# A change to a kernel

A Trainium2 kernel in raw Bass. Each change is traced through the code before it is run; then its result is given, and at the end why.

## The inputs

From the reference program:

~~~python
kernel_name = 'mk_conv_seq_d4_conv_nhwc256_r4_2fbc25'
~~~

The reference program's inputs, by name, type and shape:

~~~text
x: float32 [8, 16, 16, 64]
L0_conv_wq: float32 [64, 8]
L0_conv_bq: float32 [8]
L0_conv_wk: float32 [64, 8]
L0_conv_bk: float32 [8]
L0_conv_wv: float32 [64, 64]
L0_conv_bv: float32 [64]
L1_conv_gn_scale: float32 [64]
L1_conv_gn_bias: float32 [64]
L1_conv_Wq: float32 [64, 64]
L1_conv_bq: float32 [64]
L1_conv_Wk: float32 [64, 64]
L1_conv_bk: float32 [64]
L1_conv_Wv: float32 [64, 64]
L1_conv_bv: float32 [64]
L1_conv_Wo: float32 [64, 64]
L1_conv_bo: float32 [64]
L2_conv_in_proj_w: float32 [192, 64]
L2_conv_in_proj_b: float32 [192]
L2_conv_out_w: float32 [64, 64]
L2_conv_out_b: float32 [64]
L2_conv_w1: float32 [256, 64]
L2_conv_b1: float32 [256]
L2_conv_w2: float32 [64, 256]
L2_conv_b2: float32 [64]
L2_conv_g1: float32 [64]
L2_conv_beta1: float32 [64]
L2_conv_g2: float32 [64]
L2_conv_beta2: float32 [64]
L3_conv_w1: float32 [1, 1, 64, 128]
L3_conv_b1: float32 [128]
L3_conv_g1: float32 [128]
L3_conv_be1: float32 [128]
L3_conv_m1: float32 [128]
L3_conv_v1: float32 [128]
L3_conv_w2: float32 [3, 3, 4, 128]
L3_conv_b2: float32 [128]
L3_conv_g2: float32 [128]
L3_conv_be2: float32 [128]
L3_conv_m2: float32 [128]
L3_conv_v2: float32 [128]
L3_conv_w3: float32 [1, 1, 128, 64]
L3_conv_b3: float32 [64]
~~~

## The kernel

This version passes the check below. Parts that the changes do not touch are left out, as marked.

~~~python
from contextlib import ExitStack
import concourse.bass as bass
from concourse import mybir
F32 = mybir.dt.float32
F32R = mybir.dt.float32r
ALU = mybir.AluOpType
ACT = mybir.ActivationFunctionType
AX = mybir.AxisListType
IMAGES, SIDE, CH = 8, 16, 64
TOK = SIDE * SIDE
PAIRS = IMAGES // 2
GROUPS = PAIRS // 2
BLK = TOK // 128
RC = CH // 8
HEADS, HD = 8, 8
DFF = 256
FH = DFF // 128
CM = 128
PAD = SIDE + 2
HEX_RUNS = [[(-1, 0), (0, 0), (1, 0)], [(0, -1), (0, 1)], [(1, -1), (-1, 1)]]
NB = sum(len(run) for run in HEX_RUNS)
EPS_GN, EPS_LN, EPS_BN = 1e-6, 1e-5, 1e-3
# ... lines 23 to 27 left out
COL = {"L0_conv_bq": 0, "L0_conv_bk": 1}
# ... lines 29 to 32 left out
COLS = COL["L2_conv_b1"] + FH
STRIPS, CONV_BLOCKS = 4, CM // 32
PACKS = {
    "p0": [("wqk0", 128), ("wv0_bd", 128), ("vcol", COLS), ("ident", 128)],
    "p1": [("wq1_bd", 128), ("wk1_bd", 128), ("wv1T_bd", 128), ("wo1_bd", 128), ("pairavg", 128),
           ("centre", 128), ("pairdiff", 128)],
    "p2": [("inT_bd", 3 * 128), ("outw_bd", 128), ("w1T", DFF), ("w2", DFF),
           ("mean64", 128), ("head_sum", 48), ("c1", 2 * CM), ("ctap", CONV_BLOCKS * 3 * 32), ("c3", CH)],
}
def pack_width(pack):
    return sum(n for _, n in PACKS[pack])
def build(nc, t, out):
    ctx = ExitStack()
    with ctx:
        def sb(name, *shape):
            return ctx.enter_context(nc.sbuf_tensor(name, list(shape), F32))
        def sem(name):
            return ctx.enter_context(nc.semaphore(name))
        low = [ctx.enter_context(nc.psum_tensor(f"bank{i}", [128, 512], F32)) for i in range(6)]
        duo = ctx.enter_context(nc.psum_tensor("duo", [128, 1024], F32))
        bank = [b[:, :] for b in low] + [duo[:, 0:512], duo[:, 512:1024]]
        S_BANK = bank[0:3]
        T_BANK = bank[3:5]
        O_BANK = bank[5]
        W_BANK = bank[6:8]
        CAST_BANKS = [(bank[0], bank[1]), (bank[2], bank[3])]
        D_BANK = bank[4:6]
        head_cast = sb("head_cast", 128, 2 * PAIRS, 128)
        head_cast_r = ctx.enter_context(nc.sbuf_tensor("head_cast_r", [128, 2 * PAIRS, 128], F32R))
# ... lines 62 to 65 left out
        packed = {p: sb(p, 128, pack_width(p)) for p in PACKS}
        table = {}
        for p, parts in PACKS.items():
            at = 0
            for name, n in parts:
                table[name] = packed[p][:, at:at + n]
                at += n
        vcol, ident, centre = table["vcol"], table["ident"], table["centre"]
        inT = table["inT_bd"].rearrange("p (k m) -> p k m", k=3)
        head_sum = table["head_sum"]
        c1 = table["c1"].rearrange("p (i m) -> p i m", i=2)
        ctap = table["ctap"].rearrange("p (r t m) -> p r t m", r=CONV_BLOCKS, t=3)
        wvo1 = sb("wvo1", 128, 128)
        outc = sb("outc", 128, 128)
        w2c = sb("w2c", 128, FH, CH)
        cb = sb("cb", 128, 3)
        qb8 = sb("qb8", 128, 1)
        bnv = sb("bnv", 128, 2)
        bnr = sb("bnr", 128, 2)
        bninv = sb("bninv", 128, 2)
        c1s = sb("c1s", 128, 2, CM)
        ctaps = sb("ctaps", 128, CONV_BLOCKS, 3, 32)
        bnsh = sb("bnsh", 128, 2)
        xT = sb("xT", 128, PAIRS, TOK)
        q0 = sb("q0", 128, GROUPS, TOK)
        kz0 = sb("kz0", 128, IMAGES, TOK)
        v0 = sb("v0", 128, PAIRS * BLK, 128)
# ... lines 93 to 118 left out
        att = sb("att", 128, 2, NB, 64)
        att_hi = ctx.enter_context(nc.sbuf_tensor("att_hi", [128, 2, NB, 64], F32R))
        att_lo = ctx.enter_context(nc.sbuf_tensor("att_lo", [128, 2, NB, 64], F32R))
        avsum = sb("avsum", 128, 2, NB // 2, TOK)
        w1_hi = ctx.enter_context(nc.sbuf_tensor("w1_hi", [128, DFF], F32R))
        w1_lo = ctx.enter_context(nc.sbuf_tensor("w1_lo", [128, DFF], F32R))
        x1s = ctx.enter_context(nc.sbuf_tensor("x1s", [128, GROUPS, 2, 512], F32R))
        sq = sb("sq", 128, 2, 512)
        lnv = sb("lnv", 128, 2, 512)
        rstd = sb("rstd", 128, 2, 512)
        xhat = sb("xhat", 128, 2, 512)
        x1 = sb("x1", 128, GROUPS, 512)
        x2 = yT[:, :, :].rearrange("p (g j) n -> p g (j n)", g=GROUPS)
        ffh = sb("ffh", 128, 2, FH, 2, 512)
        strips = sb("strips", 128, 2, CONV_BLOCKS, 2, PAD, SIDE)
        products = [qkprod[:, 0, :, :], qkprod[:, 1, :, :]] + [
            ffh[:, i, :, :, :].rearrange("p a b c -> p (a b c)")[:, 0:NB * TOK]
            .rearrange("p (k n) -> p k n", k=NB) for i in range(2)]
        c2out = ffh[:, 0, :, :, :]
        fin = xT[:, :, :].rearrange("p (g j) n -> p g (j n)", g=GROUPS)
        x_in = [sem(f"x_in{j}") for j in range(PAIRS)]
        tables_in = {p: sem(f"{p}_in") for p in PACKS}
# ... lines 141 to 168 left out
        att_f32, att_upper, att_lower = sem("att_f32"), sem("att_upper"), sem("att_lower")
        cast_ps, avprod_sb, avsum_sb = sem("cast_ps"), sem("avprod_sb"), sem("avsum_sb")
        av_used = sem("av_used")
        d_ps, sq_sb, var_ps = sem("d_ps"), sem("sq_sb"), sem("var_ps")
        lnv_sb, rstd_sb = sem("lnv_sb"), sem("rstd_sb")
        xhat_sb, ln_out = sem("xhat_sb"), sem("ln_out")
        w1_split, x1_upper, x1_lower = sem("w1_split"), sem("x1_upper"), sem("x1_lower")
        ff_ps, ff_act, ff_dve = sem("ff_ps"), sem("ff_act"), sem("ff_dve")
        c1_ps, c1_sb, c2_ps, c2_sb = sem("c1_ps"), sem("c1_sb"), sem("c2_ps"), sem("c2_sb")
        shifted = sem("shifted")
        bn_ready, bnrow_ps, taps_ready = sem("bn_ready"), sem("bnrow_ps"), sem("taps_ready")
        c3_ps, fin_sb = sem("c3_ps"), sem("fin_sb")
        def col(name, k=0):
            r = COL[name] + k
            return vcol[:, r:r + 1]
        def hexview(buf, j, run, rows=SIDE, row0=0):
            (q0, r0), (q1_, r1_) = run[0], run[1]
            step = (r1_ - r0) * PAD + (q1_ - q0)
            base = buf[:, j, 1 + r0 + row0:1 + r0 + row0 + rows, 1 + q0:1 + q0 + SIDE]
            a = [list(x) for x in base.ap]
            return bass.AP(tensor=base.tensor, offset=base.offset,
                           ap=[a[0], [step, len(run)]] + a[1:])
        def rep(ap, n):
            a = [list(x) for x in ap.ap]
            return bass.AP(tensor=ap.tensor, offset=ap.offset, ap=[a[0], [0, n]] + a[1:])
        def key_product(engine, j, r):
            k0, n = RUN_START[r], len(HEX_RUNS[r])
            return engine.tensor_tensor(
                products[j][:, k0:k0 + n, :].rearrange("p k (a b) -> p k a b", b=SIDE),
                rep(q2[:, j, :].rearrange("p (a b) -> p a b", b=SIDE), n),
                hexview(k2, j, HEX_RUNS[r]), ALU.mult)
        block = ctx.enter_context(nc.Block())
        NATT = 2 * IMAGES
        SLOTS = NATT + 3
        QK2_SLOTS, V2_SLOTS = (13, 15, 17, 18), (14, 16, 17, 18)
        L0_BANKS = [(bank[6], bank[7], bank[5]), (bank[3], bank[4], bank[2])]
        OUT_BANK = [O_BANK] * (NATT // 2 - 1) + [T_BANK[0]]
        PROJ2 = [(bank[6], bank[7], bank[6])] * 2 + [(bank[1], bank[2], bank[0])] * 2
        POOL_RUNS = [(0, 2), (0, 2), (2,), (2,)]
        RUN_START = [0, 3, 5]
        UNITS = [(0, 0), (1, 0), (0, 1), (1, 1), (2, 0), (2, 1), (3, 0), (3, 1)]
        LAST_UNIT = [3, 4, 6, 8]
        def flat(ap):
            return ap.rearrange("p a b -> p (a b)")
        def shift(engine, c, r, s):
            d, f = (slice(1, SIDE), slice(0, SIDE - 1)) if s == 0 else (slice(0, SIDE - 1), slice(1, SIDE))
            return engine.tensor_copy(strips[32 * s:32 * s + 32, c % 2, r, :, 1:1 + SIDE, d],
                                      strips[32:64, c % 2, r, :, 1:1 + SIDE, f])
        @block.sync
        def _(sp):
            xd = t["xT"].rearrange("p (j n) -> p j n", j=PAIRS)
            for j in (0, 1):
                sp.dma_start(xT[:, j, :], xd[:, j, :]).then_inc(x_in[j], 16)
            for j in (2, 3):
                sp.dma_start(xT[:, j, :], xd[:, j, :]).then_inc(x_in[j], 16)
            sp.dma_start(packed["p2"][:, :], t["p2"]).then_inc(tables_in["p2"], 16)
            for gr in range(GROUPS):
                sp.wait_ge(fin_sb, gr + 1)
                sp.dma_start(out[:, 512 * gr:512 * gr + 512], fin[:, gr, :]).then_inc(stored, 16)
            sp.wait_ge(stored, 16 * GROUPS)
        @block.gpsimd
        def _(pool):
# ... lines 231 to 239 left out
            g.memset(epsgn[:, :], 0.0).then_inc(pool_step, 1)
            pool.wait_ge(pool_step, 5)
            g.memset(epsgn[:, 1:2], EPS_GN).then_inc(eps_ready, 1)
            v = head_cast[:, :, :].rearrange("p u (a b) -> p u a b", b=HD)
            g.affine_select(out=v, in_=v, compare_op=ALU.not_equal, fill=1.0, base=0,
                            pattern=[[-16, 2 * PAIRS], [-1, 16], [0, HD]], channel_multiplier=1)\
                .then_inc(consts, 1)
            pool.wait_ge(tables_in["p0"], 16)
            for buf, k in ((k2, 1), (v2, 2)):
                for h in range(GROUPS):
                    g.tensor_scalar(buf[:, 2 * h:2 * h + 2, :, :].rearrange("p a b c -> p (a b c)"),
                                    zeros[:, :], col("in_proj_b", k), None, ALU.add).then_inc(kv2_border, 1)
            pool.wait_ge(bn_ready, 1)
            g.tensor_tensor(bnr[:, :], bnv[:, :], minus_half[:, 0:2], ALU.pow).then_inc(bn_ready, 1)
            for j in range(PAIRS):
                pool.wait_ge(gvar_ready, j + 1)
                g.tensor_tensor(grs[:, j:j + 1], gvar[:, j:j + 1], minus_half[:, 0:1], ALU.pow)\
                    .then_inc(grs_ready, 1)
            for j in range(PAIRS):
                pool.wait_ge(q2_sb, j + 1)
                pool.wait_ge(k2_sb, j + 1)
                for r in POOL_RUNS[j]:
                    ins = key_product(g, j, r)
                ins.then_inc(prod_pool, 1)
            for m, (j, c) in enumerate(UNITS):
                pool.wait_ge(avprod_sb, m + 1)
                if j >= 2 and c == 0:
                    pool.wait_ge(av_used, j - 1)
                total, terms = [b.rearrange("p k (h c n) -> p k h c n", h=2, c=2)[:, :, :, c, :]
                                for b in (avsum[:, j % 2, :, :], products[j])]
# ... lines 270 to 272 left out
        def _(act):
            s = nc.scalar
            for p in ("p0", "p1"):
                act.dma_start(packed[p][:, :], t[p]).then_inc(tables_in[p], 16)
            s.preload_act_table_set("natural_log_exp_and_others")
            act.wait_ge(tables_in["p0"], 16)
            s.activation(qb8[:, :], col("L1_conv_bq"), ACT.Copy, scale=CH ** -0.5).then_inc(qb8_ready, 1)
            act.wait_ge(zeroed, 1)
            def keys_queries0(gr):
                act.wait_ge(qk0_ps, gr + 1)
                qb, kb, _ = L0_BANKS[gr]
                s.activation(q0[:, gr, :], qb[:, 0:TOK], ACT.Relu, bias=col("L0_conv_bq")).then_inc(q0_sb, 1)
                for n in range(2):
                    h = slice(32 * n, 32 * n + 32)
                    s.activation(kz0[h, 4 * gr + n, :], kb[h, 0:TOK], ACT.Relu,
                                 bias=col("L0_conv_bk")[h]).then_inc(kz0_act, 1)
            keys_queries0(0)
            def exps(n):
                act.wait_ge(max_ready, n + 1)
                if n >= 3:
                    act.wait_ge(norm_done, BLK * (n - 2))
                for b in range(BLK):
                    s.activation(prob[:, n % 3, b, :], S_BANK[n % 3][:, b * TOK:(b + 1) * TOK], ACT.Exp,
                                 bias=nmax[:, n, b:b + 1], accum_out=rsum[:, n, b:b + 1]).then_inc(exp_done, 1)
            def copy_probT(n):
                act.wait_ge(probT_ps, n + 1)
                if n >= 4:
                    act.wait_ge(pv_ps, n // 2 - 1)
                s.activation(flat(probT[:, n % 4, :, :]), T_BANK[n % 2], ACT.Copy).then_inc(probT_sb, 1)
            def keys_queries1(j):
                if j == 0:
                    act.wait_ge(qb8_ready, 1)
                    act.wait_ge(zeroed, 2)
                act.wait_ge(qkv1_ps, 3 * j + 1)
                s.activation(q1[:, j, :], W_BANK[0][:, 0:TOK], ACT.Identity, bias=qb8[:, :],
                             scale=CH ** -0.5).then_inc(q1_sb, 1)
                act.wait_ge(qkv1_ps, 3 * j + 2)
                for i in range(2):
                    h = slice(64 * i, 64 * i + 64)
                    s.activation(kz1[h, 2 * j + i, :], W_BANK[1][h, 0:TOK], ACT.Identity,
                                 bias=col("L1_conv_bk")[h]).then_inc(k1_sb, 1)
            def values1(j):
                act.wait_ge(qkv1_ps, 3 * j + 3)
                s.activation(flat(v1[:, 2 * j:2 * j + 2, :]), W_BANK[0][:, 0:TOK], ACT.Copy).then_inc(v1_sb, 1)
            def keys_queries2(j):
                act.wait_ge(kv2_border, 4)
                act.wait_ge(qkv2_ps, 3 * j + 1)
                s.activation(q2[:, j, :], PROJ2[j][0][:, 0:TOK], ACT.Identity, bias=col("in_proj_b", 0))\
                    .then_inc(q2_sb, 1)
                act.wait_ge(qkv2_ps, 3 * j + 2)
                s.activation(k2[:, j, 1:1 + SIDE, 1:1 + SIDE],
                             PROJ2[j][1][:, 0:TOK].rearrange("p (a b) -> p a b", b=SIDE),
                             ACT.Identity, bias=col("in_proj_b", 1)).then_inc(k2_sb, 1)
            def values2(j):
                act.wait_ge(qkv2_ps, 3 * j + 3)
                s.activation(v2[:, j, 1:1 + SIDE, 1:1 + SIDE],
                             PROJ2[j][2][:, 0:TOK].rearrange("p (a b) -> p a b", b=SIDE),
                             ACT.Identity, bias=col("in_proj_b", 2)).then_inc(v2_sb, 1)
            for n in range(SLOTS):
                if n < NATT:
                    exps(n)
                if n == 0:
                    keys_queries0(1)
                if n in (6, 8, 10, 12):
                    keys_queries1(n // 2 - 3)
                if n in (7, 9, 11, 13):
                    values1((n - 7) // 2)
                if 2 <= n <= NATT:
                    copy_probT(n - 2)
                if n == NATT:
                    copy_probT(n - 1)
                if n in QK2_SLOTS:
                    keys_queries2(QK2_SLOTS.index(n))
                if n in V2_SLOTS:
                    values2(V2_SLOTS.index(n))
            for c in range(2):
                act.wait_ge(hex_shift, c + 1)
                s.activation(flat(sexp[:, c, :, :]), flat(sexp[:, c, :, :]), ACT.Exp,
                             scale=float(HD) ** -0.5).then_inc(hex_exp, 1)
                act.wait_ge(att_f32, c + 1)
                s.activation(flat(att_hi[:, c, :, :]), flat(att[:, c, :, :]), ACT.Copy).then_inc(att_upper, 1)
            def squares(n):
                if n < 2:
                    act.wait_ge(av_used, 2 * n + 2)
                else:
                    act.wait_ge(d_ps, n - 1)
                    act.wait_ge(var_ps, n - 1)
                s.activation(sq[:, n % 2, :], D_BANK[n % 2], ACT.Square, bias=cb[:, n // 2:n // 2 + 1])\
                    .then_inc(sq_sb, 1)
            def inverse_std(n):
                act.wait_ge(var_ps, n + 1)
                s.activation(lnv[:, n % 2, :], bank[6], ACT.Ln, bias=epsln[:, :]).then_inc(lnv_sb, 1)
                act.wait_ge(lnv_sb, n + 1)
                if n >= 2:
                    act.wait_ge(xhat_sb, n - 1)
                s.activation(rstd[:, n % 2, :], lnv[:, n % 2, :], ACT.Exp, scale=-0.5).then_inc(rstd_sb, 1)
            def upper_inputs(gr):
                act.wait_ge(xhat_sb, gr + 1)
                for i in range(2):
                    h = slice(64 * i, 64 * i + 64)
                    s.activation(x1s[h, gr, i, :], xhat[h, gr, :], ACT.Identity, bias=col("L2_conv_beta1")[h],
                                 scale=col("L2_conv_g1")[h]).then_inc(x1_upper, 1)
            def relu_ff(gr):
                for h in range(FH):
                    act.wait_ge(ff_ps, 2 * FH * gr + h + 1)
                    s.activation(ffh[:, gr, h, 0, :], bank[h], ACT.Relu,
                                 bias=col("L2_conv_b1", h)).then_inc(ff_act, 1)
            def conv1_out(c):
                act.wait_ge(c1_ps, c + 1)
                if c == 0:
                    act.wait_ge(bn_ready, 3)
                    act.wait_ge(zeroed, 3)
                if c >= 2:
                    act.wait_ge(c2_ps, c - 1)
                for r in range(CONV_BLOCKS):
                    h = slice(32 * r, 32 * r + 32)
                    s.activation(strips[32:64, c % 2, r, :, 1:1 + SIDE, :],
                                 bank[c][h, :].rearrange("p (j a b) -> p j a b", j=2, b=SIDE),
                                 ACT.Relu, bias=bnsh[h, 0:1]).then_inc(c1_sb, 1)
            def conv2_out(c):
                act.wait_ge(c2_ps, c + 1)
                s.activation(c2out[:, c // 2, c % 2, :], bank[7 - c % 2], ACT.Relu,
                             bias=bnsh[:, 1:2]).then_inc(c2_sb, 1)
            squares(0)
            inverse_std(0)
            upper_inputs(0)
            squares(1)
            relu_ff(0)
            inverse_std(1)
            upper_inputs(1)
            squares(2)
            relu_ff(1)
            inverse_std(2)
            squares(3)
            conv1_out(0)
            inverse_std(3)
            conv1_out(1)
            conv2_out(0)
            conv1_out(2)
            conv1_out(3)
            conv2_out(1)
            conv2_out(2)
            conv2_out(3)
        @block.vector
        def _(dve):
            v = nc.vector
            step = [0]
            def done(ins):
                step[0] += 1
                ins.then_inc(dve_step, 1)
                dve.wait_ge(dve_step, step[0])
            dve.wait_ge(tables_in["p0"], 16)
            dve.wait_ge(zeroed, 1)
            def keys_values0(gr):
                dve.wait_ge(qk0_ps, gr + 1)
                for n in range(2, 4):
                    h = slice(32 * n, 32 * n + 32)
                    v.tensor_scalar(kz0[h, 4 * gr + n, :], L0_BANKS[gr][1][h, 0:TOK],
                                    col("L0_conv_bk")[h], 0.0, ALU.add, ALU.max).then_inc(kz0_dve, 1)
                dve.wait_ge(v0_ps, gr + 1)
                v.tensor_copy(flat(v0[:, 4 * gr:4 * gr + 4, :]), L0_BANKS[gr][2]).then_inc(v0_sb, 1)
            keys_values0(0)
            def maxes(n):
                dve.wait_ge(scores_ps, n + 1)
                v.tensor_reduce(nmax[:, n, :], S_BANK[n % 3].rearrange("p (b m) -> p b m", b=BLK),
                                AX.X, ALU.max, negate=True).then_inc(max_ready, 1)
            def normalise(n):
                dve.wait_ge(exp_done, BLK * (n + 1))
                done(v.reciprocal(rrec[:, n, :], rsum[:, n, :]))
                if n >= 2:
                    dve.wait_ge(probT_ps, n - 1)
                for b in range(BLK):
                    v.tensor_scalar(probn[:, n % 2, b, :], prob[:, n % 3, b, :], rrec[:, n, b:b + 1], None,
                                    ALU.mult).then_inc(norm_done, 1)
            def residual(p):
                j = p % PAIRS
                dve.wait_ge(pv_ps, p + 1)
                bias, src, dst = (col("L0_conv_bv"), xT, yT) if p < PAIRS else (cb[:, 2:3], yT, zT)
                v.scalar_tensor_tensor(out=dst[:, j, :], in0=OUT_BANK[p][:, 0:TOK], scalar=bias, in1=src[:, j, :],
                                       op0=ALU.add, op1=ALU.add).then_inc(attn_out, 1)
            def stats(j):
                dve.wait_ge(attn_out, j + 1)
                done(v.bn_stats(bnst[:, j, :], yT[:, j, :]))
                v.bn_aggr(mv[:, j, :], bnst[:, j, :]).then_inc(stats_sb, 1)
            def group_variance(j):
                dve.wait_ge(gstats_ps, j + 1)
                dve.wait_ge(eps_ready, 1)
                v.tensor_tensor(gmv[:, j, :], O_BANK[:, 0:3], epsgn[:, :], ALU.add).then_inc(gstats_sb, 1)
                dve.wait_ge(gstats_sb, j + 1)
                v.scalar_tensor_tensor(out=gvar[:, j:j + 1], in0=gmv[:, j, 2:3], scalar=gmv[:, j, 2:3],
                                       in1=gmv[:, j, 1:2], op0=ALU.mult, op1=ALU.add).then_inc(gvar_ready, 1)
            def group_norm(j):
                dve.wait_ge(grs_ready, j + 1)
                done(v.tensor_scalar(gsc[:, j:j + 1], grs[:, j:j + 1], col("L1_conv_gn_scale"), None, ALU.mult))
                done(v.scalar_tensor_tensor(out=gbi[:, j:j + 1], in0=gmv[:, j, 0:1], scalar=gsc[:, j:j + 1],
                                            in1=col("L1_conv_gn_bias"), op0=ALU.mult, op1=ALU.subtract))
                v.tensor_scalar(hT[:, j, :], yT[:, j, :], gsc[:, j:j + 1], gbi[:, j:j + 1],
                                ALU.mult, ALU.subtract).then_inc(h_ready, 1)
            def prepared():
                dve.wait_ge(prep_ps, 1)
                v.tensor_copy(wvo1[:, :], W_BANK[0][:, 0:128])
                v.tensor_copy(outc[:, :], W_BANK[0][:, 128:256])
                v.tensor_copy(flat(w2c[:, :, :]), W_BANK[0][:, 256:384])
                v.tensor_copy(cb[:, 0:2], W_BANK[0][:, 384:386])
                v.tensor_tensor(cb[:, 2:3], W_BANK[0][:, 386:387], col("L1_conv_bo"), ALU.add)\
                    .then_inc(prep_sb, 1)
            def batch_norm_variances():
                for k, nm in enumerate(("L3_conv_v1", "L3_conv_v2")):
                    ins = v.tensor_scalar(bnv[:, k:k + 1], col(nm), EPS_BN, None, ALU.add)
                ins.then_inc(bn_ready, 1)
            def batch_norm():
                dve.wait_ge(bn_ready, 2)
                for k, (gm, b, mn, be) in enumerate((("L3_conv_g1", "L3_conv_b1", "L3_conv_m1", "L3_conv_be1"),
                                                     ("L3_conv_g2", "L3_conv_b2", "L3_conv_m2", "L3_conv_be2"))):
                    v.tensor_tensor(bnv[:, k:k + 1], col(b), col(mn), ALU.subtract)
                    done(v.tensor_tensor(bninv[:, k:k + 1], bnr[:, k:k + 1], col(gm), ALU.mult))
                    ins = v.scalar_tensor_tensor(out=bnsh[:, k:k + 1], in0=bnv[:, k:k + 1],
                                                 scalar=bninv[:, k:k + 1], in1=col(be),
                                                 op0=ALU.mult, op1=ALU.add)
                ins.then_inc(bn_ready, 1)
            def key_products(j):
                dve.wait_ge(q2_sb, j + 1)
                dve.wait_ge(k2_sb, j + 1)
                for r in range(len(HEX_RUNS)):
                    if r not in POOL_RUNS[j]:
                        ins = key_product(v, j, r)
                ins.then_inc(prod_dve, 1)
            for n in range(SLOTS):
# ... lines 501 to 524 left out
                if n == 4:
                    v.tensor_copy(w1_hi[:, :], table["w1T"]).then_inc(w1_split, 1)
                if n == SLOTS - 1:
                    dve.wait_ge(w1_split, 1)
                    v.tensor_tensor(w1_lo[:, :], table["w1T"], w1_hi[:, :].bitcast(F32), ALU.subtract)\
                        .then_inc(w1_split, 1)
                    v.tensor_copy(flat(head_cast_r[:, :, :]), flat(head_cast[:, :, :])).then_inc(cast_r, 1)
            dve.wait_ge(hexs_ps, GROUPS)
            sc = duo[:, 0:NB * 128].rearrange("p (k c n) -> p c k n", k=NB, c=2)
            def maxima(c):
                return v.tensor_reduce(smax[:, c, :], sc[:, c, :, :].rearrange("p k n -> p n k"), AX.X, ALU.max)
            def less_maxima(c):
                v.tensor_tensor(sexp[:, c, :, :], sc[:, c, :, :], rep(smax[:, c, :], NB),
                                ALU.subtract).then_inc(hex_shift, 1)
            def sums(c):
                dve.wait_ge(hex_exp, c + 1)
                done(v.tensor_reduce(ssum[:, c, :], sexp[:, c, :, :].rearrange("p k n -> p n k"), AX.X, ALU.add))
            def weights(c):
                done(v.reciprocal(ssum[:, c, :], ssum[:, c, :]))
                v.tensor_tensor(att[:, c, :, :], sexp[:, c, :, :], rep(ssum[:, c, :], NB), ALU.mult)\
                    .then_inc(att_f32, 1)
            def lower_halves(c):
                dve.wait_ge(att_upper, c + 1)
                v.tensor_tensor(att_lo[:, c, :, :], att[:, c, :, :], att_hi[:, c, :, :].bitcast(F32),
                                ALU.subtract).then_inc(att_lower, 1)
            def weighted_values(m):
                j, c = UNITS[m]
                dve.wait_ge(cast_ps, m + 1)
                for h in range(2):
                    k0 = 0
                    src = CAST_BANKS[m % 2][h][:, 0:NB * 64].rearrange("p (k a b) -> p k a b", k=NB, b=SIDE)
                    for run in HEX_RUNS:
                        k1 = k0 + len(run)
                        ins = v.tensor_tensor(
                            products[j][:, k0:k1, 128 * h + 64 * c:128 * h + 64 * c + 64]
                            .rearrange("p k (a b) -> p k a b", b=SIDE),
                            src[:, k0:k1, :, :], hexview(v2, j, run, SIDE // 4, SIDE // 2 * h + SIDE // 4 * c),
                            ALU.mult)
                        k0 = k1
                ins.then_inc(avprod_sb, 1)
            done(maxima(0))
            less_maxima(0)
            done(maxima(1))
            sums(0)
            weights(0)
# ... lines 570 to 572 left out
            weights(1)
            weighted_values(0)
            lower_halves(1)
            for m in range(1, 2 * PAIRS):
                weighted_values(m)
            dve.wait_ge(bnrow_ps, 1)
            for i in range(2):
                v.tensor_tensor(c1s[:, i, :], c1[:, i, :], bank[7][:, 0:128], ALU.mult)
            v.tensor_tensor(ctaps[:, :, :, :], ctap,
                            rep(bank[7][:, 128:256], 3).rearrange("p t (r m) -> p r t m", m=32), ALU.mult)\
                .then_inc(taps_ready, 1)
            def layer_norm(n):
                gr = n % 2
                dst, gain, shift = ((x1, "L2_conv_g1", "L2_conv_beta1") if n < 2
                                    else (x2, "L2_conv_g2", "L2_conv_beta2"))
                dve.wait_ge(rstd_sb, n + 1)
                v.scalar_tensor_tensor(out=xhat[:, gr, :], in0=D_BANK[gr], scalar=cb[:, n // 2:n // 2 + 1],
                                       in1=rstd[:, gr, :], op0=ALU.add, op1=ALU.mult).then_inc(xhat_sb, 1)
                dve.wait_ge(xhat_sb, n + 1)
                v.tensor_scalar(dst[:, gr, :], xhat[:, gr, :], col(gain), col(shift), ALU.mult, ALU.add)\
                    .then_inc(ln_out, 1)
            def lower_inputs(gr):
                dve.wait_ge(ln_out, gr + 1)
                for i in range(2):
                    h, other = slice(64 * i, 64 * i + 64), slice(64 - 64 * i, 128 - 64 * i)
                    dve.wait_ge(x1_upper, 2 * gr + i + 1)
                    v.tensor_tensor(x1s[other, gr, i, :], x1[h, gr, :], x1s[h, gr, i, :].bitcast(F32),
                                    ALU.subtract).then_inc(x1_lower, 1)
            def relu_ff(gr):
                for h in range(FH):
                    dve.wait_ge(ff_ps, 2 * FH * gr + FH + h + 1)
                    v.tensor_scalar(ffh[:, gr, h, 1, :], bank[FH + h], col("L2_conv_b1", h), 0.0,
                                    ALU.add, ALU.max).then_inc(ff_dve, 1)
            def shifts(c):
                if c >= 2:
                    dve.wait_ge(c2_ps, c - 1)
                for r in range(CONV_BLOCKS):
                    dve.wait_ge(c1_sb, CONV_BLOCKS * c + r + 1)
                    shift(v, c, r, 0)
                    shift(v, c, r, 2).then_inc(shifted, 1)
            def finish(gr):
                dve.wait_ge(c3_ps, gr + 1)
                v.tensor_scalar(fin[:, gr, :], D_BANK[gr], col("L3_conv_b3"), 0.0, ALU.add, ALU.max)\
                    .then_inc(fin_sb, 1)
            layer_norm(0)
            lower_inputs(0)
            relu_ff(0)
            layer_norm(1)
            lower_inputs(1)
            relu_ff(1)
            layer_norm(2)
            shifts(0)
            layer_norm(3)
            shifts(1)
            shifts(2)
            shifts(3)
            finish(0)
            finish(1)
        @block.tensor
        def _(pe):
            mm = nc.tensor.matmul
            pe.wait_ge(tables_in["p0"], 16)
            def project0(gr):
                v_bank = L0_BANKS[gr][2]
                for j in range(2):
                    pe.wait_ge(x_in[2 * gr + j], 16)
                    for n in range(2):
                        ins = mm(L0_BANKS[gr][n][64 * j:64 * j + 64, 0:TOK],
                                 table["wqk0"][:, 64 * n:64 * n + 64], xT[:, 2 * gr + j, :],
                                 start=True, stop=True)
# ... lines 643 to 699 left out
            def prepare():
                pe.wait_ge(tables_in["p1"], 16)
                pe.wait_ge(tables_in["p2"], 16)
                pe.wait_ge(q0_sb, 1)
                b = W_BANK[0]
# ... lines 705 to 709 left out
                for k, name in enumerate(("L2_conv_out_b", "L2_conv_b2")):
                    mm(b[:, 384 + k:385 + k], centre, col(name), start=True, stop=True)
                mm(b[:, 386:387], table["wo1_bd"], col("L1_conv_bv"), start=True, stop=True).then_inc(prep_ps, 1)
            def group_stats(j):
                pe.wait_ge(stats_sb, j + 1)
                mm(O_BANK[:, 0:2], table["pairavg"], mv[:, j, :], start=True, stop=True)
                mm(O_BANK[:, 2:3], table["pairdiff"], mv[:, j, 0:1], start=True, stop=True)\
                    .then_inc(gstats_ps, 1)
            def project1(j):
                pe.wait_ge(h_ready, j + 1)
                if j == 0:
                    pe.wait_ge(prep_sb, 1)
                    pe.wait_ge(kz0_act, 2)
                    pe.wait_ge(kz0_dve, 2)
                else:
                    pe.wait_ge(v1_sb, j)
                mm(W_BANK[0][:, 0:TOK], table["wq1_bd"], hT[:, j, :], start=True, stop=True).then_inc(qkv1_ps, 1)
                if j:
                    pe.wait_ge(k1_sb, 2 * j)
                mm(W_BANK[1][:, 0:TOK], table["wk1_bd"], hT[:, j, :], start=True, stop=True).then_inc(qkv1_ps, 1)
            def project1_values(j):
                pe.wait_ge(q1_sb, j + 1)
                for b in range(BLK):
                    ins = mm(W_BANK[0][:, b * 128:b * 128 + 128],
                             hT[:, j, b * 128:b * 128 + 128], wvo1[:, :], start=True, stop=True)
                ins.then_inc(qkv1_ps, 1)
            def project2(j, k):
# ... lines 737 to 751 left out
                if k == 2 and j == 3:
                    pe.wait_ge(v2_sb, 3)
                mm(PROJ2[j][k][:, 0:TOK], inT[:, k, :], zT[:, j, :], start=True, stop=True).then_inc(qkv2_ps, 1)
            def head_sums(gr):
                if gr == 0:
# ... lines 757 to 814 left out
            def centre_input(gr):
                pe.wait_ge(attn_out, 2 * PAIRS)
                pe.wait_ge(probT_sb, NATT)
                mm(D_BANK[gr], centre, zT[:, 2 * gr:2 * gr + 2, :].rearrange("p a b -> p (a b)"),
                   start=True, stop=False)
            def out_single(j):
                o = D_BANK[j // 2][:, TOK * (j % 2):TOK * (j % 2) + TOK]
                pe.wait_ge(avprod_sb, LAST_UNIT[j])
                mm(o, outc[:, :], products[j][:, NB - 1, :], start=False, stop=False)
            def out_sums(j):
                o = D_BANK[j // 2][:, TOK * (j % 2):TOK * (j % 2) + TOK]
                pe.wait_ge(avsum_sb, LAST_UNIT[j])
                for k in range(NB // 2):
                    ins = mm(o, outc[:, :], avsum[:, j % 2, k, :], start=False,
                             stop=j % 2 == 1 and k == NB // 2 - 1)
                ins.then_inc(av_used, 1)
            def batch_norm_rows():
                pe.wait_ge(bn_ready, 3)
                pe.wait_ge(hex_shift, 2)
                for k in range(2):
                    b = bninv[:, k:k + 1]
                    column = bass.AP(tensor=b.tensor, offset=b.offset, ap=[list(b.ap[0]), [0, 128]])
                    ins = mm(bank[7][:, 128 * k:128 * k + 128], column, ident, start=True, stop=True)
                ins.then_inc(bnrow_ps, 1)
            def variance(n):
                pe.wait_ge(sq_sb, n + 1)
                if n:
                    pe.wait_ge(lnv_sb, n)
                mm(bank[6], table["mean64"], sq[:, n % 2, :], start=True, stop=True).then_inc(var_ps, 1)
            def feed_forward1(gr):
                pe.wait_ge(w1_split, 2)
                for i in range(2):
                    pe.wait_ge(x1_lower, 2 * gr + i + 1)
                    for h in range(FH):
                        if gr:
                            pe.wait_ge(ff_act if i == 0 else ff_dve, h + 1)
                        for w in (w1_hi, w1_lo):
                            ins = mm(bank[FH * i + h], w[:, 128 * h:128 * h + 128], x1s[:, gr, i, :],
                                     start=w is w1_hi, stop=w is w1_lo)
                        ins.then_inc(ff_ps, 1)
            def feed_forward2(gr):
                mm(D_BANK[gr], centre, x1[:, gr, :], start=True, stop=False)
                for h in range(FH):
                    pe.wait_ge(ff_act, 2 * gr + h + 1)
                    pe.wait_ge(ff_dve, 2 * gr + h + 1)
                    for i in range(2):
                        ins = mm(D_BANK[gr][64 * i:64 * i + 64, :], w2c[:, h, :], ffh[:, gr, h, i, :],
                                 start=False, stop=h == FH - 1)
                ins.then_inc(d_ps, 1)
            def conv1(c):
                gr, i = c // 2, c % 2
                pe.wait_ge(ln_out, 3 + gr)
                if c == 0:
                    pe.wait_ge(taps_ready, 1)
                    pe.wait_ge(ff_act, 4)
                    pe.wait_ge(ff_dve, 4)
                mm(bank[c], c1s[:, i, :], x2[:, gr, :], start=True, stop=True).then_inc(c1_ps, 1)
            def conv2(c):
                pe.wait_ge(shifted, CONV_BLOCKS * (c + 1))
                if c == 1:
                    pe.wait_ge(lnv_sb, 4)
                if c >= 2:
                    pe.wait_ge(c2_sb, c - 1)
                for ty in range(3):
                    for r in range(CONV_BLOCKS):
                        ins = mm(bank[7 - c % 2][32 * r:32 * r + 32, :], ctaps[:, r, ty, :],
                                 strips[:, c % 2, r, :, ty:ty + SIDE, :], start=ty == 0, stop=ty == 2)
                ins.then_inc(c2_ps, 1)
            def residual(gr):
                pe.wait_ge(ln_out, 3 + gr)
                mm(D_BANK[gr], ident, x2[:, gr, :], start=True, stop=False)
            def conv3(gr):
                for i in range(2):
                    pe.wait_ge(c2_sb, 2 * gr + i + 1)
                    ins = mm(D_BANK[gr][64 * i:64 * i + 64, :], table["c3"], c2out[:, gr, i, :],
                             start=False, stop=True)
                ins.then_inc(c3_ps, 1)
            centre_input(0)
# ... lines 893 to 905 left out
            out_sums(1)
            out_single(2)
            out_single(3)
            variance(0)
            out_sums(2)
            out_sums(3)
            feed_forward1(0)
            variance(1)
            feed_forward2(0)
            feed_forward1(1)
            variance(2)
            feed_forward2(1)
            conv1(0)
            variance(3)
            conv1(1)
            residual(0)
# ... lines 922 to 930 left out
_OUT = "out_dram"
def packed_inputs(inputs):
    import numpy as np
    f = {k: np.asarray(v) for k, v in inputs.items()}
    part = {name: np.zeros((128, n), np.float32) for p in PACKS.values() for name, n in p}
    def diagonal(name, w):
        part[name][0:64, 0:64] = w
        part[name][64:128, 64:128] = w
# ... lines 939 to 948 left out
    for k in range(3):
        b = f["L2_conv_in_proj_b"][CH * k:CH * k + CH]
        part["vcol"][:, COL["in_proj_b"] + k] = np.concatenate([b, b])
    for h in range(FH):
        part["vcol"][:, COL["L2_conv_b1"] + h] = f["L2_conv_b1"][128 * h:128 * h + 128]
    diagonal("wv0_bd", f["L0_conv_wv"])
    diagonal("wq1_bd", f["L1_conv_Wq"])
# ... lines 956 to 958 left out
    diagonal("outw_bd", f["L2_conv_out_w"])
    for k in range(3):
        w = f["L2_conv_in_proj_w"][CH * k:CH * k + CH].T
        for i in range(2):
            part["inT_bd"][64 * i:64 * i + 64, 128 * k + 64 * i:128 * k + 64 * i + 64] = w
    part["w1T"][:, :] = np.concatenate([f["L2_conv_w1"].T] * 2)
    for i in range(2):
        part["c1"][64 * i:64 * i + 64, CM * i:CM * i + CM] = f["L3_conv_w1"][0, 0]
    part["w2"][0:CH, :] = f["L2_conv_w2"]
    part["c3"][:, :] = f["L3_conv_w3"][0, 0]
    for r in range(CONV_BLOCKS):
        for ty in range(3):
            for tx in range(3):
                for g in range(8):
                    at = 32 * (3 * r + ty) + 4 * g
                    m = 32 * r + 4 * g
                    part["ctap"][32 * tx + 4 * g:32 * tx + 4 * g + 4, at:at + 4] = \
                        f["L3_conv_w2"][ty, tx, :, m:m + 4]
    eye = np.eye(128, dtype=np.float32)
    part["ident"][:, :] = eye
    part["pairavg"][:, :] = np.kron(np.eye(64), np.full((2, 2), 0.5))
    part["pairdiff"][:, :] = np.kron(np.eye(64), np.array([[0.5, -0.5], [-0.5, 0.5]]))
    part["mean64"][:, :] = np.kron(np.eye(2), np.full((64, 64), 1.0 / CH))
# ... lines 982 to 987 left out
def kernel(**inputs):
# ... lines 989 to 993 left out
    aps = {name: nc.dram_tensor(f"in_{name}", a.shape, F32, kind="ExternalInput").ap()
           for name, a in arrays.items()}
    out = nc.dram_tensor(_OUT, (128, PAIRS * TOK), F32, kind="ExternalOutput").ap()
# ... lines 997 to 1001 left out
~~~

## The check

Each version is built for the chip and then run in the instruction-level simulator with its race detector on. The run must end, and the outputs must be finite and agree with the reference within bounds. A version can fail by a data race, a semaphore race, a deadlock, NaN or inf, wrong values, a read of memory that it has not written, or a refusal by the build. The simulator fills memory that was never written with NaN and refuses most reads of bytes that still belong to an earlier tile. The race detector takes semaphore waits and drains, with what follows from them, as order. Queue order serves between TensorE's matmuls and transposes, except in the row-tile case below; on another engine it does not order a compute instruction's write after an earlier compute instruction's read, whatever the distance. It also counts as data races, when nothing orders them, two engines on one PSUM bank and 32-partition quadrant, reads included; two matmuls from different row tiles of one tiling mode into one bank and quadrant; and two Pool instructions in which different Q7 cores both read or both write the same 16 partitions, the cores being counted from each operand's start partition. A wait on an engine's compute instruction covers its earlier compute instructions. Most reads of SBUF or PSUM bytes last written under another tensor's name are refused, padding included.

## Change 1, to the kernel above

~~~diff
--- before.py
+++ after.py
@@ -37,7 +37,7 @@
     "p1": [("wq1_bd", 128), ("wk1_bd", 128), ("wv1T_bd", 128), ("wo1_bd", 128), ("pairavg", 128),
            ("centre", 128), ("pairdiff", 128)],
     "p2": [("inT_bd", 3 * 128), ("outw_bd", 128), ("w1T", DFF), ("w2", DFF),
-           ("mean64", 128), ("head_sum", 48), ("c1", 2 * CM), ("ctap", CONV_BLOCKS * 3 * 32), ("c3", CH)],
+           ("mean64", 128), ("head_sum", 48), ("c1", CM), ("ctap", CONV_BLOCKS * 3 * 32), ("c3", CH)],
 }
 def pack_width(pack):
     return sum(n for _, n in PACKS[pack])
@@ -73,7 +73,7 @@
         vcol, ident, centre = table["vcol"], table["ident"], table["centre"]
         inT = table["inT_bd"].rearrange("p (k m) -> p k m", k=3)
         head_sum = table["head_sum"]
-        c1 = table["c1"].rearrange("p (i m) -> p i m", i=2)
+        c1 = table["c1"]
         ctap = table["ctap"].rearrange("p (r t m) -> p r t m", r=CONV_BLOCKS, t=3)
         wvo1 = sb("wvo1", 128, 128)
         outc = sb("outc", 128, 128)
@@ -83,7 +83,11 @@
         bnv = sb("bnv", 128, 2)
         bnr = sb("bnr", 128, 2)
         bninv = sb("bninv", 128, 2)
-        c1s = sb("c1s", 128, 2, CM)
+        c1s = sb("c1s", 128, CM)
+        c1_hi = ctx.enter_context(nc.sbuf_tensor("c1_hi", [128, CM], F32R))
+        c1_lo = ctx.enter_context(nc.sbuf_tensor("c1_lo", [128, CM], F32R))
+        centre_r = ctx.enter_context(nc.sbuf_tensor("centre_r", [128, 2, 128], F32R))
+        ident_r = ctx.enter_context(nc.sbuf_tensor("ident_r", [128, 2, 128], F32R))
         ctaps = sb("ctaps", 128, CONV_BLOCKS, 3, 32)
         bnsh = sb("bnsh", 128, 2)
         xT = sb("xT", 128, PAIRS, TOK)
@@ -122,7 +126,7 @@
         avsum = sb("avsum", 128, 2, NB // 2, TOK)
         w1_hi = ctx.enter_context(nc.sbuf_tensor("w1_hi", [128, DFF], F32R))
         w1_lo = ctx.enter_context(nc.sbuf_tensor("w1_lo", [128, DFF], F32R))
-        x1s = ctx.enter_context(nc.sbuf_tensor("x1s", [128, GROUPS, 2, 512], F32R))
+        xs = ctx.enter_context(nc.sbuf_tensor("xs", [128, GROUPS, 2, 512], F32R))
         sq = sb("sq", 128, 2, 512)
         lnv = sb("lnv", 128, 2, 512)
         rstd = sb("rstd", 128, 2, 512)
@@ -172,7 +176,8 @@
         d_ps, sq_sb, var_ps = sem("d_ps"), sem("sq_sb"), sem("var_ps")
         lnv_sb, rstd_sb = sem("lnv_sb"), sem("rstd_sb")
         xhat_sb, ln_out = sem("xhat_sb"), sem("ln_out")
-        w1_split, x1_upper, x1_lower = sem("w1_split"), sem("x1_upper"), sem("x1_lower")
+        stacked = sem("stacked")
+        w1_split, x_upper, x_lower = sem("w1_split"), sem("x_upper"), sem("x_lower")
         ff_ps, ff_act, ff_dve = sem("ff_ps"), sem("ff_act"), sem("ff_dve")
         c1_ps, c1_sb, c2_ps, c2_sb = sem("c1_ps"), sem("c1_sb"), sem("c2_ps"), sem("c2_sb")
         shifted = sem("shifted")
@@ -208,6 +213,7 @@
         RUN_START = [0, 3, 5]
         UNITS = [(0, 0), (1, 0), (0, 1), (1, 1), (2, 0), (2, 1), (3, 0), (3, 1)]
         LAST_UNIT = [3, 4, 6, 8]
+        AFFINE = [("L2_conv_g1", "L2_conv_beta1"), ("L2_conv_g2", "L2_conv_beta2")]
         def flat(ap):
             return ap.rearrange("p a b -> p (a b)")
         def shift(engine, c, r, s):
@@ -251,6 +257,13 @@
                                     zeros[:, :], col("in_proj_b", k), None, ALU.add).then_inc(kv2_border, 1)
             pool.wait_ge(bn_ready, 1)
             g.tensor_tensor(bnr[:, :], bnv[:, :], minus_half[:, 0:2], ALU.pow).then_inc(bn_ready, 1)
+            pool.wait_ge(tables_in["p1"], 16)
+            for i in range(2):
+                for half in range(2):
+                    h = slice(64 * half, 64 * half + 64)
+                    g.tensor_copy(centre_r[h, i, :], centre[64 * i:64 * i + 64, :])
+                    ins = g.tensor_copy(ident_r[h, i, :], ident[64 * i:64 * i + 64, :])
+            ins.then_inc(stacked, 1)
             for j in range(PAIRS):
                 pool.wait_ge(gvar_ready, j + 1)
                 g.tensor_tensor(grs[:, j:j + 1], gvar[:, j:j + 1], minus_half[:, 0:1], ALU.pow)\
@@ -329,14 +342,14 @@
                              PROJ2[j][2][:, 0:TOK].rearrange("p (a b) -> p a b", b=SIDE),
                              ACT.Identity, bias=col("in_proj_b", 2)).then_inc(v2_sb, 1)
             for n in range(SLOTS):
+                if n in (7, 9, 11, 13):
+                    values1((n - 7) // 2)
                 if n < NATT:
                     exps(n)
                 if n == 0:
                     keys_queries0(1)
                 if n in (6, 8, 10, 12):
                     keys_queries1(n // 2 - 3)
-                if n in (7, 9, 11, 13):
-                    values1((n - 7) // 2)
                 if 2 <= n <= NATT:
                     copy_probT(n - 2)
                 if n == NATT:
@@ -366,12 +379,13 @@
                 if n >= 2:
                     act.wait_ge(xhat_sb, n - 1)
                 s.activation(rstd[:, n % 2, :], lnv[:, n % 2, :], ACT.Exp, scale=-0.5).then_inc(rstd_sb, 1)
-            def upper_inputs(gr):
-                act.wait_ge(xhat_sb, gr + 1)
+            def upper_halves(n):
+                gain, shift = AFFINE[n // 2]
+                act.wait_ge(xhat_sb, n + 1)
                 for i in range(2):
                     h = slice(64 * i, 64 * i + 64)
-                    s.activation(x1s[h, gr, i, :], xhat[h, gr, :], ACT.Identity, bias=col("L2_conv_beta1")[h],
-                                 scale=col("L2_conv_g1")[h]).then_inc(x1_upper, 1)
+                    s.activation(xs[h, n % 2, i, :], xhat[h, n % 2, :], ACT.Identity, bias=col(shift)[h],
+                                 scale=col(gain)[h]).then_inc(x_upper, 1)
             def relu_ff(gr):
                 for h in range(FH):
                     act.wait_ge(ff_ps, 2 * FH * gr + h + 1)
@@ -395,17 +409,19 @@
                              bias=bnsh[:, 1:2]).then_inc(c2_sb, 1)
             squares(0)
             inverse_std(0)
-            upper_inputs(0)
             squares(1)
+            upper_halves(0)
+            inverse_std(1)
             relu_ff(0)
-            inverse_std(1)
-            upper_inputs(1)
+            upper_halves(1)
             squares(2)
             relu_ff(1)
             inverse_std(2)
+            upper_halves(2)
             squares(3)
             conv1_out(0)
             inverse_std(3)
+            upper_halves(3)
             conv1_out(1)
             conv2_out(0)
             conv1_out(2)
@@ -576,28 +592,29 @@
             for m in range(1, 2 * PAIRS):
                 weighted_values(m)
             dve.wait_ge(bnrow_ps, 1)
-            for i in range(2):
-                v.tensor_tensor(c1s[:, i, :], c1[:, i, :], bank[7][:, 0:128], ALU.mult)
+            done(v.tensor_tensor(c1s[:, :], c1, bank[7][:, 0:128], ALU.mult))
+            done(v.tensor_copy(c1_hi[:, :], c1s[:, :]))
+            v.tensor_tensor(c1_lo[:, :], c1s[:, :], c1_hi[:, :].bitcast(F32), ALU.subtract)
             v.tensor_tensor(ctaps[:, :, :, :], ctap,
                             rep(bank[7][:, 128:256], 3).rearrange("p t (r m) -> p r t m", m=32), ALU.mult)\
                 .then_inc(taps_ready, 1)
             def layer_norm(n):
                 gr = n % 2
-                dst, gain, shift = ((x1, "L2_conv_g1", "L2_conv_beta1") if n < 2
-                                    else (x2, "L2_conv_g2", "L2_conv_beta2"))
+                dst, (gain, shift) = (x1, x2)[n // 2], AFFINE[n // 2]
                 dve.wait_ge(rstd_sb, n + 1)
                 v.scalar_tensor_tensor(out=xhat[:, gr, :], in0=D_BANK[gr], scalar=cb[:, n // 2:n // 2 + 1],
                                        in1=rstd[:, gr, :], op0=ALU.add, op1=ALU.mult).then_inc(xhat_sb, 1)
                 dve.wait_ge(xhat_sb, n + 1)
                 v.tensor_scalar(dst[:, gr, :], xhat[:, gr, :], col(gain), col(shift), ALU.mult, ALU.add)\
                     .then_inc(ln_out, 1)
-            def lower_inputs(gr):
-                dve.wait_ge(ln_out, gr + 1)
+            def lower_halves_ln(n):
+                gr, x = n % 2, (x1, x2)[n // 2]
+                dve.wait_ge(ln_out, n + 1)
                 for i in range(2):
                     h, other = slice(64 * i, 64 * i + 64), slice(64 - 64 * i, 128 - 64 * i)
-                    dve.wait_ge(x1_upper, 2 * gr + i + 1)
-                    v.tensor_tensor(x1s[other, gr, i, :], x1[h, gr, :], x1s[h, gr, i, :].bitcast(F32),
-                                    ALU.subtract).then_inc(x1_lower, 1)
+                    dve.wait_ge(x_upper, 2 * n + i + 1)
+                    v.tensor_tensor(xs[other, gr, i, :], x[h, gr, :], xs[h, gr, i, :].bitcast(F32),
+                                    ALU.subtract).then_inc(x_lower, 1)
             def relu_ff(gr):
                 for h in range(FH):
                     dve.wait_ge(ff_ps, 2 * FH * gr + FH + h + 1)
@@ -615,14 +632,16 @@
                 v.tensor_scalar(fin[:, gr, :], D_BANK[gr], col("L3_conv_b3"), 0.0, ALU.add, ALU.max)\
                     .then_inc(fin_sb, 1)
             layer_norm(0)
-            lower_inputs(0)
+            lower_halves_ln(0)
+            layer_norm(1)
             relu_ff(0)
-            layer_norm(1)
-            lower_inputs(1)
+            lower_halves_ln(1)
             relu_ff(1)
             layer_norm(2)
+            lower_halves_ln(2)
             shifts(0)
             layer_norm(3)
+            lower_halves_ln(3)
             shifts(1)
             shifts(2)
             shifts(3)
@@ -843,17 +862,19 @@
                 mm(bank[6], table["mean64"], sq[:, n % 2, :], start=True, stop=True).then_inc(var_ps, 1)
             def feed_forward1(gr):
                 pe.wait_ge(w1_split, 2)
+                pe.wait_ge(stacked, 1)
                 for i in range(2):
-                    pe.wait_ge(x1_lower, 2 * gr + i + 1)
+                    pe.wait_ge(x_lower, 2 * gr + i + 1)
                     for h in range(FH):
                         if gr:
                             pe.wait_ge(ff_act if i == 0 else ff_dve, h + 1)
                         for w in (w1_hi, w1_lo):
-                            ins = mm(bank[FH * i + h], w[:, 128 * h:128 * h + 128], x1s[:, gr, i, :],
+                            ins = mm(bank[FH * i + h], w[:, 128 * h:128 * h + 128], xs[:, gr, i, :],
                                      start=w is w1_hi, stop=w is w1_lo)
                         ins.then_inc(ff_ps, 1)
             def feed_forward2(gr):
-                mm(D_BANK[gr], centre, x1[:, gr, :], start=True, stop=False)
+                for i in range(2):
+                    mm(D_BANK[gr], centre_r[:, i, :], xs[:, gr, i, :], start=i == 0, stop=False)
                 for h in range(FH):
                     pe.wait_ge(ff_act, 2 * gr + h + 1)
                     pe.wait_ge(ff_dve, 2 * gr + h + 1)
@@ -863,12 +884,14 @@
                 ins.then_inc(d_ps, 1)
             def conv1(c):
                 gr, i = c // 2, c % 2
-                pe.wait_ge(ln_out, 3 + gr)
+                pe.wait_ge(x_lower, c + 5)
                 if c == 0:
                     pe.wait_ge(taps_ready, 1)
                     pe.wait_ge(ff_act, 4)
                     pe.wait_ge(ff_dve, 4)
-                mm(bank[c], c1s[:, i, :], x2[:, gr, :], start=True, stop=True).then_inc(c1_ps, 1)
+                for w in (c1_hi, c1_lo):
+                    ins = mm(bank[c], w[:, :], xs[:, gr, i, :], start=w is c1_hi, stop=w is c1_lo)
+                ins.then_inc(c1_ps, 1)
             def conv2(c):
                 pe.wait_ge(shifted, CONV_BLOCKS * (c + 1))
                 if c == 1:
@@ -881,8 +904,9 @@
                                  strips[:, c % 2, r, :, ty:ty + SIDE, :], start=ty == 0, stop=ty == 2)
                 ins.then_inc(c2_ps, 1)
             def residual(gr):
-                pe.wait_ge(ln_out, 3 + gr)
-                mm(D_BANK[gr], ident, x2[:, gr, :], start=True, stop=False)
+                pe.wait_ge(x_lower, 2 * gr + 6)
+                for i in range(2):
+                    mm(D_BANK[gr], ident_r[:, i, :], xs[:, gr, i, :], start=i == 0, stop=False)
             def conv3(gr):
                 for i in range(2):
                     pe.wait_ge(c2_sb, 2 * gr + i + 1)
@@ -909,8 +933,8 @@
             variance(0)
             out_sums(2)
             out_sums(3)
+            variance(1)
             feed_forward1(0)
-            variance(1)
             feed_forward2(0)
             feed_forward1(1)
             variance(2)
@@ -962,8 +986,7 @@
         for i in range(2):
             part["inT_bd"][64 * i:64 * i + 64, 128 * k + 64 * i:128 * k + 64 * i + 64] = w
     part["w1T"][:, :] = np.concatenate([f["L2_conv_w1"].T] * 2)
-    for i in range(2):
-        part["c1"][64 * i:64 * i + 64, CM * i:CM * i + CM] = f["L3_conv_w1"][0, 0]
+    part["c1"][:, :] = np.concatenate([f["L3_conv_w1"][0, 0]] * 2)
     part["w2"][0:CH, :] = f["L2_conv_w2"]
     part["c3"][:, :] = f["L3_conv_w3"][0, 0]
     for r in range(CONV_BLOCKS):
~~~

### Trace

1. Hunks in order.
- `PACKS`: `c1` narrows from `2 * CM` to `CM`; later p2 offsets move.
- `c1` view becomes [128, 128].
- `c1s` becomes [128, 128]; new F32R `c1_hi`, `c1_lo`, `centre_r`, `ident_r`.
- `x1s` renamed `xs`; semaphores `stacked`, `x_upper`, `x_lower`; list `AFFINE`.
- Pool: wait on `tables_in["p1"]`, eight copies into `centre_r` and `ident_r`, then `stacked` +1.
- ACT: `values1` moves ahead of `exps(n)`.
- ACT: `upper_halves(n)`, n = 0..3, writes `xs`, reads `xhat`; tail reordered.
- DVE: `c1s`, `c1_hi`, `c1_lo`; `lower_halves_ln(n)`, n = 0..3; tail reordered.
- PE: `feed_forward1` waits on `stacked`; `feed_forward2`, `conv1`, `residual` read `xs`; `variance(1)` moves before `feed_forward1(0)`.
- Host: `c1` holds the weight twice, stacked on partitions.

2. Pool copies: operands and cores. The Trainium skill, "GPSIMD Engine Reference", states that core k serves partitions 16k to 16k+15 of an instruction and that consecutive Pool instructions are no barrier between cores. The check counts cores from each operand's start partition. The loop has no wait; only the last copy increments.
- i=0, half=0: write `centre_r[0:64, 0]`, read `centre[0:64]`; read partitions 0-15 by core 0, up to 48-63 by core 3.
- i=0, half=1: write `centre_r[64:128, 0]`, read `centre[0:64]` again; read cores 0-3 as before; write partitions 64-79 by core 0 counted from start 64.
- i=1, half=0: write `centre_r[0:64, 1]`, read `centre[64:128]`; partitions 64-79 read by core 0.
- i=1, half=1: write `centre_r[64:128, 1]`, read `centre[64:128]`; same cores.

Inside the loop, partitions 0-63 are always read and written from start 0, and partitions 64-127 always from start 64. Do two of these eight disagree on the core for one 16-partition group? No: group 64-79 is core 0 in every one that touches it.

3. Neighbours of those copies on Pool. Just before them stands `g.tensor_tensor(bnr[:, :], bnv[:, :], minus_half[:, 0:2], ALU.pow).then_inc(bn_ready, 1)`. Its operands start at partition 0 and span 128, so partitions 64-79 are read and written by core 4. The second new copy writes `centre_r[64:128, 0, :]`, partitions 64-79 by core 0. The only wait between them is `pool.wait_ge(tables_in["p1"], 16)`, a DMA semaphore that does not follow from the pow. Pool never waits on `bn_ready` at 2 or on `kv2_border`. So two Pool instructions have different cores writing the same 16 partitions, and at i=1 different cores reading partitions 64-79 (`bnv` by core 4, `centre[64:128]` by core 0). The check's rule is stated in partitions, not bytes. The tensors differ, yet the wording covers the pair; two reads of the same partitions count too, which points to a rule on partitions.

After the loop comes `pool.wait_ge(gvar_ready, 1)` and the `grs[:, 0:1]` pow over 128 partitions, core 4 on 64-79. `gvar_ready` comes from DVE, which never waits on `stacked`; PE waits on it only in `feed_forward1`, far later. That pair is unordered as well. The printed Pool instructions of the passing code start at partition 0; lines 231-239 and 270-272 are left out. This is a data race by the check's third special rule, early in the run.

4. `values1` move. `values1(0)` at n=7 waits `qkv1_ps >= 3`, from `project1_values(0)`, which waits `q1_sb >= 1`, given at n=6. Now `exps(7)` stands behind it. If PE issued something before `project1_values(0)` that needs `exp_done` of slot 7, a cycle would form. The PE slot order (attend, scores, transposes) is left out, so this stays undecided.

5. Tail, deadlock. PE: `variance(0)`, `out_sums(2)`, `out_sums(3)`, `variance(1)` needs `sq_sb >= 2`, `lnv_sb >= 1`. ACT: `squares(0)`, `inverse_std(0)`, `squares(1)` (waits `av_used >= 4`, from `out_sums(3)`): met. `upper_halves(0)` needs `xhat_sb >= 1`, from `layer_norm(0)`. `feed_forward1(0)` needs `x_lower` 1, 2 from `lower_halves_ln(0)`. DVE `layer_norm(1)` needs `rstd_sb >= 2` from `inverse_std(1)`, needing `var_ps >= 2`, already issued. `feed_forward1(1)` needs `x_lower` 3, 4: `upper_halves(1)` follows ACT `relu_ff(0)`, which needs only `ff_ps` 1, 2. `conv1(0)` needs `x_lower >= 5`: `upper_halves(2)` after `inverse_std(2)`, after `variance(2)`, which precedes `conv1(0)`. `variance(3)` needs `squares(3)`, ahead of `conv1_out(0)`. `upper_halves(3)` needs `layer_norm(3)`, behind `shifts(0)`, which needs `c1_sb` 1-4 from `conv1_out(0)`, earlier on ACT. No cycle in the printed part.

6. Counts. `x_upper` and `x_lower` rise by 2 per n. `conv1(c)` waits c+5: c=0 reads `xs[:,0,0]`, the 5th increment; c=3 reads `xs[:,1,1]`, the 8th. `residual(gr)` waits 6 and 8, both halves. They match.

7. Reuse of `xs`. `upper_halves(2)` overwrites `xs[h,0,i]`, read by `feed_forward2(0)` and `lower_halves_ln(0)`. ACT's `squares(2)` waited `d_ps >= 1`, the last matmul of `feed_forward2(0)`, and PE had waited `x_lower >= 2`. `squares(3)` waits `d_ps >= 2` for group 1. DVE's writes follow `x_upper` 5-8. Covered.

8. Reuse of `xhat`. `layer_norm(2)` overwrites `xhat[:,0]`, read by `upper_halves(0)`; DVE waited `x_upper >= 2` in `lower_halves_ln(0)`. `layer_norm(3)` is covered by `x_upper >= 4`. Its own earlier read is covered by `dve.wait_ge(ln_out, n + 1)`.

9. PSUM. `squares(1)` reads bank 5 and `layer_norm(1)` reads bank 5 after `rstd_sb >= 2`, a later ACT instruction. `feed_forward2(0)` writes bank 4, read by `layer_norm(0)`, ordered through `x_lower`. `variance(1)` rewrites bank 6 after `lnv_sb >= 1`; `variance(2)` after `lnv_sb >= 2`. `residual(0)` writes bank 4 after `x_lower >= 6`, which follows `layer_norm(2)`.

10. Values. `xs[:,gr,i]` holds the upper part of image half i on partitions h and the lower part on `other`. `centre_r[:, i]` repeats rows 64i..64i+63 on both halves, so the product gives rows i times (upper + lower). Entries of `ident` are exact; `centre` is filled in lines left out. `c1` stacked twice works like `w1T`. `c1_lo` reads `c1s` and `c1_hi` after two `done` waits; `taps_ready` covers it.

11. Legality. F32R matmuls write whole banks; `start=i == 0` clears the bank once, and the later fp32 matmuls accumulate. Whether Pool may write F32R or move partitions 0-63 to 64-127, the Trainium skill does not say. SBUF grows about 2 KiB.

12. Weighing. The ACT, DVE and PE changes close on printed waits. The Pool copies starting at partition 64 sit unordered between full-width Pool instructions, which the check counts as a race on every schedule, provided its rule goes by partitions as worded. A build refusal of the Pool copies and a cycle from step 4 are possible but not shown. The forecast is a data race between the `bnr` pow and `centre_r[64:128, 0, :]`.

Verdict before the run: it fails with a data race (chance of passing: 30 in 100).

### Result

The version failed with a data race.

~~~text
RaceCondition: Serialization hazard (Pool instruction with Q7 core 4 writing SBUF partitions 64-79 then Pool instruction with Q7 core 0 writing SBUF partitions 64-79): the earlier instruction is Pool instruction #20 and engine Pool is only synchronized with Pool instructions through #12 when the current instruction issues; two Q7 cores both reading, or both writing, the same 16 SBUF partitions at the same time can corrupt data and hang the Pool engine (seen on trn2 hardware). Make the Pool engine wait for the earlier instruction's completion before it issues the current one.
Earlier instruction:
I-83 :  PL TensorTensor wait:S[bn_ready]>=1 out=[dt.float32@bnr_set:[[2, 128], [1, 2]]] in=[dt.float32@bnv_set:[[2, 128], [1, 2]], dt.float32@minus_half_set:[[4, 128], [1, 2]]] op=AluOpType.pow  update:S[bn_ready]++1
Current instruction:
I-87 :  PL TensorCopy out=[dt.float32r@centre_r_set+16384:[[256, 64], [1, 128]]] in=[dt.float32@p1_set+640:[[896, 64], [1, 128]]] 
~~~

## Trying a fix

Step 3 found it: instruction #20 is the `bnr` pow, core 4 writing partitions 64-79; the current copy writes `centre_r` there with core 0, Pool being synchronized only through #12. Pool needs a wait on `bn_ready` at 2 before the copies, and on `stacked` before the `grs` pow.

~~~diff
--- before.py
+++ after.py
@@ -258,4 +258,5 @@
             pool.wait_ge(bn_ready, 1)
             g.tensor_tensor(bnr[:, :], bnv[:, :], minus_half[:, 0:2], ALU.pow).then_inc(bn_ready, 1)
+            pool.wait_ge(bn_ready, 2)
             pool.wait_ge(tables_in["p1"], 16)
             for i in range(2):
@@ -265,4 +266,5 @@
                     ins = g.tensor_copy(ident_r[h, i, :], ident[64 * i:64 * i + 64, :])
             ins.then_inc(stacked, 1)
+            pool.wait_ge(stacked, 1)
             for j in range(PAIRS):
                 pool.wait_ge(gvar_ready, j + 1)
~~~

The pow itself raises `bn_ready` to 2, so the first wait covers it and all earlier Pool work. DVE's third increment waits for 2, hence follows the counted ones. The last copy raises `stacked`, so the second wait orders all eight copies before `grs`. Neither wait depends on later work. The remaining risk is a hidden fault: the earlier `values1` against left-out PE slots, or values from the F32R tables. Chance of passing: 86 in 100.

The patched version passed the check.

The first wait closes the reported pair, and the run shows that the change passes with both waits; the patched version was not run on a chip. They cure the fault: the copies stay on Pool, ordered after the `bnr` pow and before the first `grs` pow. Only overlap between these instructions' cores is given up. No run tested the `stacked` wait alone. The `values1` move, on which the forecast left a risk, passed.

## Why change 1 failed

The deciding rule is the check's: two Pool instructions may not have different Q7 cores both read, or both write, the same 16 partitions when nothing orders them, such as a wait or an explicit drain. Cores are counted from each operand's start partition.

Before the change, the `bnr` pow's printed Pool neighbours start at partition 0, so each 16-partition group stays with one core.

The message reports corruption and hangs on trn2. The Trainium skill, "GPSIMD Engine Reference", says consecutive Pool instructions are no barrier between cores, so harm on a chip is likely (not run).

The trace in hindsight. Step 3 decided it, naming the exact pair. One slip: step 3 calls the write to `centre_r[64:128, 0, :]` "the second new copy". It is the third, since `ident_r[0:64, 0, :]` comes between.

The result settles step 12's proviso: the rule goes by partitions, across different tensors. It also settles step 11's doubt for the build, which accepted the Pool copies, and the patched version passed with them. The patched version keeps the `values1` move and the reordered tails, so the cycle feared in step 4 does not arise in the simulator. Step 3's second pair, the copies against the `grs` pow, was not reported; the patched version orders it with the wait on `stacked`. Steps 3, 4 and 10 rested on left-out lines.

To carry over. When a change adds or moves a Pool compute instruction, or takes away a wait between two, work out from each operand's start partition which Q7 core serves each 16-partition group in it and in every Pool instruction not ordered with it. Where different cores both read or both write one group, look for a wait that follows from the earlier instruction's completion, or an explicit drain between them, even when the tensors differ.
